# A change to a kernel

A Trainium2 kernel in Tile for eight cores. Each change is traced through the code before it is run; then its result is given, and at the end why.

## The inputs

From the reference program:

~~~python
kernel_name = 'mk_macaron_d1_jaxref_r8_867f2d'
_drawn_inputs = setup_float32
def setup_float32(seed: int=0):
    np.random.seed(seed)
    _w = jnp.asarray
    def _L0_attn_setup():
        import jax, jax.numpy as jnp
        import numpy as np
        B, L, D = (2, 256, 128)
        H, HD = (16, 64)
        LD = 32
        key = jax.random.key(0)
        ks = jax.random.split(key, 6)
        s = lambda fan_in: 1.0 / np.sqrt(fan_in)
        x_bld = jax.random.normal(ks[0], (B, L, D), dtype=jnp.float32)
        Wq = jax.random.normal(ks[1], (D, H, HD), dtype=jnp.float32) * s(D)
        Wkv_down = jax.random.normal(ks[2], (D, LD), dtype=jnp.float32) * s(D)
        Wk_up = jax.random.normal(ks[3], (LD, H, HD), dtype=jnp.float32) * s(LD)
        Wv_up = jax.random.normal(ks[4], (LD, H, HD), dtype=jnp.float32) * s(LD)
        Wout = jax.random.normal(ks[5], (H, HD, D), dtype=jnp.float32) * s(H * HD)
        return {'x_bld': x_bld, 'Wq': Wq, 'Wkv_down': Wkv_down, 'Wk_up': Wk_up, 'Wv_up': Wv_up, 'Wout': Wout}
    _L0_attn_in = _L0_attn_setup()
    def _L0_ffn_setup():
        import jax, jax.numpy as jnp
        import numpy as np
        INT4_QMAX = 7.0
        def simulate_quantize_int4(w):
            scale = jnp.max(jnp.abs(w)) / INT4_QMAX
            q = jnp.clip(jnp.round(w / scale), -8.0, 7.0)
            return q * scale
        key = jax.random.key(0)
        k_x, k_w, k_bias, k_a, k_b = jax.random.split(key, 5)
        d_in, features, rank = (128, 128, 16)
        x = jax.random.normal(k_x, (4, 1024, d_in), dtype=jnp.float32)
        kernel = jax.random.normal(k_w, (d_in, features), dtype=jnp.float32)
        bias = jax.random.normal(k_bias, (features,), dtype=jnp.float32)
        a = jax.random.normal(k_a, (d_in, rank), dtype=jnp.float32) * (1.0 / np.sqrt(d_in))
        b = jax.random.normal(k_b, (rank, features), dtype=jnp.float32) * 0.01
        return {'x': x, 'kernel': kernel, 'bias': bias, 'a': a, 'b': b}
    _L0_ffn_in = _L0_ffn_setup()
    _d = {'L0_attn_x_bld': _L0_attn_in['x_bld'], 'L0_attn_Wq': _L0_attn_in['Wq'], 'L0_attn_Wkv_down': _L0_attn_in['Wkv_down'], 'L0_attn_Wk_up': _L0_attn_in['Wk_up'], 'L0_attn_Wv_up': _L0_attn_in['Wv_up'], 'L0_attn_Wout': _L0_attn_in['Wout'], 'L0_ffn_kernel': _L0_ffn_in['kernel'], 'L0_ffn_bias': _L0_ffn_in['bias'], 'L0_ffn_a': _L0_ffn_in['a'], 'L0_ffn_b': _L0_ffn_in['b']}
    _x0 = _d['L0_attn_x_bld']
    _d['L0_attn_x_bld'] = jax.random.normal(jax.random.fold_in(jax.random.key(0), 1), (16, 512, 128), dtype=_x0.dtype)
    del _x0
    return _d
def setup_float32(seed=0):
    import zlib
    import numpy as np
    out = dict(_drawn_inputs(seed))
    spreads = {}
    factors = {'L0_ffn_a': 8.0, 'L0_ffn_b': 8.0}
    for name, (base, spread) in spreads.items():
        noise = np.random.default_rng([zlib.crc32(name.encode()), seed]).standard_normal(out[name].shape)
        drawn = base * np.exp(spread * noise) if base else spread * noise
        out[name] = jnp.asarray(drawn.astype(out[name].dtype))
    for name, factor in factors.items():
        out[name] = (out[name] * factor).astype(out[name].dtype)
    return out
def setup_inputs():
    return {k: jnp.asarray(v).astype(jnp.bfloat16) for k, v in setup_float32(0).items()}
~~~

## The kernel

This version passes the check below.

~~~python
import concourse.bass as bass
from concourse import mybir
from concourse.libnrt import PhysicalAddress, get_dma_mask_from_physical, logical_to_physical_core_id
BF = mybir.dt.bfloat16
F32 = mybir.dt.float32
ALU = mybir.AluOpType
ACTF = mybir.ActivationFunctionType
AX = mybir.AxisListType
NT = 8
MAGIC = 12582912.0
R7 = 0.14285714924335479736328125
def input_shard_spec():
    return {"L0_attn_x_bld": (("core_a", "core_b", "hbm"), None, None)}
def kernel(tc, ins, outs):
    nc = tc.nc
    out = outs[0]
    x = ins["L0_attn_x_bld"]
    Wq, Wkv = ins["L0_attn_Wq"], ins["L0_attn_Wkv_down"]
    Wk, Wv, Wo = ins["L0_attn_Wk_up"], ins["L0_attn_Wv_up"], ins["L0_attn_Wout"]
    kern, bias, la, lb = ins["L0_ffn_kernel"], ins["L0_ffn_bias"], ins["L0_ffn_a"], ins["L0_ffn_b"]
    V, S, G, PE = nc.vector, nc.scalar, nc.gpsimd, nc.tensor
    with tc.sbuf_pool(name="cst", bufs=1) as cst, \
         tc.sbuf_pool(name="wk", bufs=5) as wk, \
         tc.sbuf_pool(name="pp", bufs=6) as pp, \
         tc.sbuf_pool(name="fb", bufs=2) as fb, \
         tc.psum_pool(name="ps", bufs=2) as ps, \
         tc.psum_pool(name="py", bufs=2) as py, \
         tc.psum_pool(name="pm", bufs=2) as pm:
        def m_tile(shape, dt, name):
            return pm.tile(shape, dt, name=name, tag="m")
        x_sb = cst.tile([128, NT, 128], BF, name="x_sb")
        xv = x.rearrange("b (t p) d -> p (b t) d", p=128)
        kern_sb = cst.tile([128, 128], BF, name="kern_sb")
        wq_sb = cst.tile([128, 8, 128], BF, name="wq_sb")
        wk_sb = cst.tile([32, 8, 128], BF, name="wk_sb")
        a_sb = cst.tile([128, 16], BF, name="a_sb")
        b_sb = cst.tile([16, 128], BF, name="b_sb")
        wkv_sb = cst.tile([128, 32], BF, name="wkv_sb")
        bias_bc = cst.tile([128, 128], BF, name="bias_bc")
        wv_sb = cst.tile([32, 8, 128], BF, name="wv_sb")
        wo_sb = cst.tile([128, 8, 128], BF, name="wo_sb")
        nc.sync.dma_start(out=kern_sb[:], in_=kern[:, :])
        S.dma_start(out=x_sb[:, 0:4, :], in_=xv[:, 0:4, :])
        nc.sync.dma_start(out=a_sb[:], in_=la[:, :])
        S.dma_start(out=wk_sb[:], in_=Wk.rearrange("c (p two) k -> c p (two k)", two=2))
        S.preload_act_table_set("natural_log_exp_and_others")
        nc.sync.dma_start(out=b_sb[:], in_=lb[:, :])
        nc.sync.dma_start(out=wq_sb[:], in_=Wq.rearrange("d (p two) k -> d p (two k)", two=2))
        nc.sync.dma_start(out=wkv_sb[:], in_=Wkv[:, :])
        nc.sync.dma_start(out=bias_bc[:], in_=bias.rearrange("(o f) -> o f", o=1).to_broadcast((128, 128)))
        nc.sync.dma_start(out=x_sb[:, 4:8, :], in_=xv[:, 4:8, :])
        nc.sync.dma_start(out=wv_sb[:], in_=Wv.rearrange("c (p two) k -> c p (two k)", two=2))
        nc.sync.dma_start(out=wo_sb[:], in_=Wo.rearrange("(p two) k o -> (two k) p o", two=2))
        ones = cst.tile([128, 128], BF, name="ones")
        ident = cst.tile([128, 128], BF, name="ident")
        cen = cst.tile([128, 128], BF, name="cen")
        wkT = cst.tile([128, 8, 2, 32], BF, name="wkT")
        wkvZ = cst.tile([128, 640], BF, name="wkvZ")
        eps = cst.tile([128, 1], F32, name="eps")
        mhalf = cst.tile([128, 4], F32, name="mhalf")
        v1 = cst.tile([128, NT, 33], BF, name="v1")
        wvT = cst.tile([128, 8, 128], BF, name="wvT")
        recv = cst.tile([128, 8, NT, 128], BF, name="recv")
        warm = cst.tile([128, 512], BF, name="warm")
        recvx = cst.tile([128, 8, NT, 128], BF, name="recvx")
        recvf = cst.tile([1, 8, 1], F32, name="recvf")
        V.memset(warm[:], 0.0)
        V.memset(ones[:], 1.0)
        G.memset(cen[:], -1.0 / 128)
        G.affine_select(out=ident[:], in_=ones[:], pattern=[[-1, 128]], base=0, channel_multiplier=1,
                        compare_op=ALU.is_equal, fill=0.0)
        G.affine_select(out=cen[:], in_=cen[:], pattern=[[-1, 128]], base=0, channel_multiplier=1,
                        compare_op=ALU.not_equal, fill=127.0 / 128)
        V.memset(wkT[:], 0.0)
        V.memset(wkvZ[:], 0.0)
        V.memset(eps[:], 1e-5)
        V.memset(v1[:], 1.0)
        V.memset(mhalf[:], -0.5)
        G.memset(wvT[:], 0.0)
        G.memset(recvf[:], 0.0)
        x1 = cst.tile([128, NT, 128], BF, name="x1")
        xpb = cst.tile([128, NT, 128], F32, name="xpb")
        x1nT = cst.tile([128, NT, 128], BF, name="x1nT")
        xT = cst.tile([128, NT, 128], BF, name="xT")
        latZ = cst.tile([128, NT, 4, 128], BF, name="latZ")
        lat4 = cst.tile([128, NT, 128], BF, name="lat4")
        wkv4 = cst.tile([128, 4, 32], BF, name="wkv4")
        V.memset(latZ[:, 2:4, :, :], 0.0)
        G.memset(latZ[:, 4:8, :, :], 0.0)
        qT = cst.tile([128, 2, 4, 512], BF, name="qT")
        r_all = cst.tile([128, NT, 16], F32, name="r_all")
        weff = cst.tile([128, 128], BF, name="weff")
        wc = cst.tile([128, 128], BF, name="wc")
        hb = cst.tile([128, 128], BF, name="hb")
        wqk = cst.tile([128, 4, 128], BF, name="wqk")
        wvo = cst.tile([128, 4, 128], BF, name="wvo")
        yn_all = cst.tile([128, NT, 4, 4, 32], BF, name="yn_all")
        def small(n):
            return cst.tile([128, 1], F32, name=n)
        def warm_up(n, cols=512):
            pz = py.tile([128, 512], F32, name="pz", tag="y")
            for _ in range(n):
                PE.matmul(pz[:, 0:cols], warm[:, 0:128], warm[:, 0:cols], start=True, stop=True)
        def stats(src, n, mv):
            st = wk.tile([128, 4, 6], F32, name="st")
            for i in range(n):
                V.bn_stats(out=st[:, i, :], in_=src[:, i, :])
            for i in range(n):
                V.bn_aggr(out=mv[:, i, :], in_=st[:, i, :])
        def rstd(mv, n, on_act):
            ve = wk.tile([128, 4], F32, name="ve")
            rs = wk.tile([128, 4], F32, name="rs")
            if on_act:
                S.activation(ve[:, 0:n], mv[:, 0:n, 1], ACTF.Ln, bias=eps[:])
                S.activation(rs[:, 0:n], ve[:, 0:n], ACTF.Exp, scale=-0.5)
            else:
                G.tensor_scalar(out=ve[:, 0:n], in0=mv[:, 0:n, 1], scalar1=1e-5, scalar2=None, op0=ALU.add)
                G.tensor_tensor(out=rs[:, 0:n], in0=ve[:, 0:n], in1=mhalf[:, 0:n], op=ALU.pow)
            return rs
        def new_mv():
            return wk.tile([128, 4, 2], F32, name="mv")
        def norm(src, mv, rs, i, dst):
            V.tensor_scalar(out=dst, in0=src, scalar1=mv[:, i, 0:1], scalar2=rs[:, i:i + 1],
                            op0=ALU.subtract, op1=ALU.mult)
        def ffn_psum(t, w, xt):
            pf = m_tile([128, 128], F32, "pf")
            PE.matmul(pf[:], xt, w[:], start=True, stop=True)
            return pf
        def put_x1(t, pf, rs):
            V.scalar_tensor_tensor(out=x1[:, t, :], in0=pf[:], scalar=rs, in1=xpb[:, t, :], op0=ALU.mult, op1=ALU.add)
        def q_half(t, h):
            pq = m_tile([128, 2, 128], F32, "pq")
            for i in range(2):
                PE.matmul(pq[:, i, :], wqk[:, 2 * h + i, :], x1nT[:, t, :], start=True, stop=True, skip_group_check=True)
            return pq
        def lat_half(t, h, pool=None):
            pl = m_tile([128, 2, 128], F32, "pl") if pool is None else pool.tile([128, 2, 128], F32, name="pl", tag="y")
            for i in range(2):
                j = 2 * h + i
                PE.matmul(pl[:, i, :], wkvZ[:, j * 128:j * 128 + 128], x1nT[:, t, :], start=True, stop=True,
                          skip_group_check=True)
            return pl
        def v_proj(t):
            pvv = m_tile([128, 32], F32, "pvv")
            PE.matmul(pvv[:], x1nT[:, t, :], wkv_sb[:], start=True, stop=True)
            V.tensor_copy(v1[:, t, 0:32], pvv[:])
        def q_cols(t):
            return qT[:, t // 4, :, (t % 4) * 128:(t % 4) * 128 + 128]
        def bias_add(t0, n):
            G.tensor_tensor(out=xpb[:, t0:t0 + n, :], in0=x_sb[:, t0:t0 + n, :],
                            in1=hb[:].unsqueeze(1).to_broadcast((128, n, 128)), op=ALU.add)
        def front1(t0):
            yield
            ts = slice(t0, t0 + 2)
            c0 = (t0 - 4) * 128
            pf = m_tile([128, 2, 128], F32, "pf2")
            for i in range(2):
                PE.matmul(pf[:, i, :], xT[:, t0 + i, :], wc[:], start=(i == 0), stop=(i == 1), skip_group_check=True)
            for i in range(2):
                put_x1(t0 + i, pf[:, i, :], state["rs4"][:, t0 - 4 + i:t0 - 3 + i])
            if t0 == 6:
                send(5, recvx[:], x1[:])
            yield
            mv = new_mv()
            stats(x1[:, ts, :], 2, mv)
            yield
            rs = rstd(mv, 2, False)
            yield
            xn = wk.tile([128, 2, 128], BF, name="xn4")
            for i in range(2):
                norm(x1[:, t0 + i, :], mv, rs, i, xn[:, i, :])
            yield
            pt2 = m_tile([128, 2, 128], BF, "pt2")
            for i in range(2):
                PE.transpose(pt2[:, i, :], xn[:, i, :], ident[:])
            V.tensor_copy(x1nT[:, ts, :], pt2[:])
            yield
            xf = x1nT[:, ts, :].rearrange("p t c -> p (t c)")
            pl = m_tile([128, 320], F32, "pl4")
            PE.matmul(pl[:, 0:256], wkv4[:].rearrange("p r c -> p (r c)"), xf, start=True, stop=False, skip_group_check=True)
            for i in range(2):
                PE.matmul(pl[:, 256 + 32 * i:288 + 32 * i], x1nT[:, t0 + i, :], wkv_sb[:], start=False, stop=(i == 1),
                          skip_group_check=True)
            V.tensor_copy(lat4[:, ts, :], pl[:, 0:256].rearrange("p (t c) -> p t c", t=2))
            V.tensor_copy(v1[:, ts, 0:32], pl[:, 256:320].rearrange("p (t c) -> p t c", t=2))
            for j in range(4):
                nc.sync.dma_start(out=latZ[32 * j:32 * j + 32, ts, j, :], in_=lat4[32 * j:32 * j + 32, ts, :])
            for g in range(4):
                yield
                pq = m_tile([128, 256], F32, "pq4")
                PE.matmul(pq[:], wqk[:, g, :], xf, start=True, stop=True)
                V.tensor_copy(qT[:, 1, g, c0:c0 + 256], pq[:])
        def y_half(t, h):
            pt = m_tile([128, 2, 128], BF, "pty")
            for g in range(2):
                PE.transpose(pt[:, g, :], yn_all[:, t, 2 * h + g, :, :].rearrange("p a c -> p (a c)"), ident[:])
            return pt
        def first_half(t):
            state["ynT7"] = ynT = cst.tile([128, 1, 4, 128], BF, name="ynT7")
            yield
            V.tensor_copy(ynT[:, 0, 0:2, :], y_half(t, 0)[:])
        def last_tail(t):
            ynT = state["ynT7"]
            yield
            po = m_tile([128, 128], F32, "pox")
            for g in range(2):
                PE.matmul(po[:], ynT[:, 0, g, :], wvo[:, g, :], start=(g == 0), stop=False)
            pt = y_half(t, 1)
            check_ok()
            V.tensor_copy(ynT[:, 0, 2:4, :], pt[:])
            check_send()
            for g in range(2, 4):
                PE.matmul(po[:], ynT[:, 0, g, :], wvo[:, g, :], start=(g == 0), stop=(g == 3))
            x2 = wk.tile([128, 1, 128], BF, name="x2")
            V.tensor_tensor(out=x2[:, 0, :], in0=po[:], in1=x1[:, t, :], op=ALU.add)
            mv = new_mv()
            stats(x2, 1, mv)
            x2b = wk.tile([128, 2, 128], F32, name="x2b")
            G.tensor_tensor(out=x2b[:, 0, :], in0=x2[:, 0, :], in1=hb[:], op=ALU.add)
            pt3 = m_tile([128, 128], BF, "pt3")
            PE.transpose(pt3[:], x2[:, 0, :], ident[:])
            xT3 = wk.tile([128, 2, 128], BF, name="xT3")
            S.copy(xT3[:, 0, :], pt3[:])
            std = wk.tile([128, 1], F32, name="std")
            S.activation(std[:], mv[:, 0, 1:2], ACTF.Sqrt, bias=eps[:])
            rs = wk.tile([128, 4], F32, name="rs")
            V.reciprocal(rs[:, 0:1], std[:])
            pf = m_tile([128, 128], F32, "pf3")
            PE.matmul(pf[:], xT3[:, 0, :], wc[:], start=True, stop=True)
            V.scalar_tensor_tensor(out=recv[:, 0, t, :], in0=pf[:], scalar=rs[:, 0:1], in1=x2b[:, 0, :],
                                   op0=ALU.mult, op1=ALU.add)
        def arms():
            for arm in tc.SwitchCoreId([mybir.EngineType.Pool, mybir.EngineType.SP], n=128):
                rank = arm.logical % 8
                yield arm, rank, [logical_to_physical_core_id(arm.logical - rank + r, trn_type="TRN2") for r in range(8)]
        def send(i, dst, src):
            for arm, rank, phys in arms():
                if rank:
                    pa = PhysicalAddress.from_phys(phys[0])
                    cc.remote_dma(dst[:, rank], src, remote_sem=cc.sems[i], pid=pa.pnc, routing_id=pa.rid,
                                  dma_engine_mask=get_dma_mask_from_physical(phys[rank], phys[0]))
                elif i == 5:
                    cc.wait_entry_barrier(synchronizes=[dst])
                elif i == 6:
                    G.tensor_copy(dst[:, 0], src)
        def take(i, phys, dst):
            total = sum(bin(get_dma_mask_from_physical(phys[r], phys[0])).count("1") for r in range(1, 8))
            cc.wait_inc(cc.sems[i], total, acquire=[dst[:, 1:8]])
        def store(i, ts):
            for arm, rank, phys in arms():
                if rank == 0:
                    take(i, phys, recv[:, :, ts[0]:ts[-1] + 1, :])
                    for t in ts:
                        nc.sync.dma_start(out=ov[:, :, t, :], in_=recv[:, :, t, :])
        def check_ok():
            ok = cst.tile([128, NT, 16], F32, name="ok")
            okb = cst.tile([128, 128], BF, name="okb")
            state["okb"] = okb
            V.tensor_scalar(out=ok[:], in0=r_all[:], scalar1=1e-20, scalar2=1e20, op0=ALU.max, op1=ALU.min)
            V.tensor_tensor(out=okb[:], in0=ok[:].rearrange("p t h -> p (t h)"),
                            in1=r_all[:].rearrange("p t h -> p (t h)"), op=ALU.is_equal)
        def check_send():
            pn = py.tile([1, 128], F32, name="pn", tag="y")
            PE.matmul(pn[:], ones[:, 0:1], state["okb"][:], start=True, stop=True)
            low = cst.tile([1, 1], F32, name="low")
            V.tensor_reduce(out=low[:], in_=pn[:], axis=AX.X, op=ALU.min)
            flag = cst.tile([1, 1], F32, name="flag")
            V.tensor_scalar(out=flag[:], in0=low[:], scalar1=127.5, scalar2=None, op0=ALU.is_lt)
            send(6, recvf[:], flag[:])
        def tail(ts):
            n, t0 = len(ts), ts[0]
            ynT = wk.tile([128, 2, 4, 128], BF, name="ynT")
            for k, t in enumerate(ts):
                yield
                pt = m_tile([128, 4, 128], BF, "pty")
                for g in range(4):
                    PE.transpose(pt[:, g, :], yn_all[:, t, g, :, :].rearrange("p a c -> p (a c)"), ident[:])
                V.tensor_copy(ynT[:, k, :, :], pt[:])
            for k, t in enumerate(ts):
                yield
                if k == 0:
                    po = m_tile([128, 2, 128], F32, "pox")
                for g in range(4):
                    PE.matmul(po[:, k, :], ynT[:, k, g, :], wvo[:, g, :], start=(g == 0), stop=(g == 3),
                              skip_group_check=True)
            x2 = wk.tile([128, 2, 128], BF, name="x2")
            V.tensor_tensor(out=x2[:, 0:n, :], in0=po[:, 0:n, :], in1=x1[:, t0:t0 + n, :], op=ALU.add)
            mv = new_mv()
            stats(x2, n, mv)
            x2b = wk.tile([128, 2, 128], F32, name="x2b")
            hbb = hb[:].unsqueeze(1).to_broadcast((128, n, 128))
            if n == 2:
                rs = rstd(mv, n, False)
            if t0 != 2:
                G.tensor_tensor(out=x2b[:, 0:n, :], in0=x2[:, 0:n, :], in1=hbb, op=ALU.add)
            yield
            if t0 == 2:
                G.tensor_tensor(out=x2b[:, 0:n, :], in0=x2[:, 0:n, :], in1=hbb, op=ALU.add)
            pt3 = m_tile([128, 2, 128], BF, "pt3")
            for k in range(n):
                PE.transpose(pt3[:, k, :], x2[:, k, :], ident[:])
            xT3 = wk.tile([128, 2, 128], BF, name="xT3")
            V.tensor_copy(xT3[:, 0:n, :], pt3[:, 0:n, :])
            yield
            if n == 1:
                rs = rstd(mv, n, True)
            pf = m_tile([128, 2, 128], F32, "pf3")
            for k in range(n):
                PE.matmul(pf[:, k, :], xT3[:, k, :], wc[:], start=True, stop=True, skip_group_check=True)
            for k, t in enumerate(ts):
                V.scalar_tensor_tensor(out=recv[:, 0, t, :], in0=pf[:, k, :], scalar=rs[:, k:k + 1], in1=x2b[:, k, :],
                                       op0=ALU.mult, op1=ALU.add)
            send(t0 // 2, recv[:, :, t0:t0 + n, :], recv[:, 0, t0:t0 + n, :])
            if t0 == 6:
                return
            yield
            store(t0 // 2, ts)
        chunks = []
        for t in range(NT):
            for jp in range(2):
                kbs = list(range(t % 4))
                kbs.insert(1 if t == NT - 1 and jp == 1 else len(kbs), t % 4)
                for i, kb in enumerate(kbs):
                    chunks.append((t // 4, t % 4, jp, kb, i == 0, i == len(kbs) - 1))
        state = {}
        def emit_S(c, before_exp=None, after_mm=None):
            b, qt, jp, kb, first, last = c
            s = ps.tile([128, 4, 2, 128], F32, name="s")
            for j in range(4):
                PE.matmul(s[:, j, :, :], latZ[:, b * 4 + kb, j, :],
                          qT[:, b, jp * 2:jp * 2 + 2, qt * 128:qt * 128 + 128], start=True, stop=True,
                          skip_group_check=True)
            if after_mm:
                after_mm()
            if before_exp:
                before_exp()
            p = pp.tile([128, 4, 2, 128], BF, name="p")
            S.activation(p[:], s[:], ACTF.Exp, scale=0.125)
            if kb == qt:
                G.affine_select(out=p[:], in_=p[:], pattern=[[0, 8], [1, 128]], base=0, channel_multiplier=-1,
                                compare_op=ALU.is_ge, fill=0.0)
            return p
        def emit_AV(c, p):
            b, qt, jp, kb, first, last = c
            t = b * 4 + qt
            if first:
                state["y", t, jp] = py.tile([128, 2, 4, 33], F32, name="y")
            y, yn = state["y", t, jp], yn_all[:, t, :, :, :]
            for g in range(2):
                for j in range(4):
                    PE.matmul(y[:, g, j, :], p[:, j, g, :], v1[:, b * 4 + kb, :],
                              start=first and g == 0 and j == 0, stop=last and g == 1 and j == 3,
                              skip_group_check=True)
            if last:
                rr = r_all[:, t, jp * 8:jp * 8 + 8].rearrange("p (g j) -> p g j", g=2)
                V.reciprocal(rr, y[:, :, :, 32])
                V.tensor_tensor(out=yn[:, jp * 2:jp * 2 + 2, :, :], in0=y[:, :, :, 0:32],
                                in1=rr.unsqueeze(3).to_broadcast((128, 2, 4, 32)), op=ALU.mult)
                if jp == 0 and t == 7:
                    add("t7a", first_half(t))
                if jp == 1:
                    if t in (1, 3, 5):
                        add("t%d" % t, tail((t - 1, t)))
                    elif t >= 6:
                        add("t%d" % t, tail((t,)) if t == 6 else last_tail(t))
        early = {4: "f2"}
        table = {
            3: "f2 f2", 4: "f2 f3", 6: "f3", 7: "f3", 8: "f3 f4", 9: "f4", 10: "f3 f4", 11: "f3 w", 12: "f4 f6", 13: "f4 f6",
            14: "f6 t1", 15: "f4 f4", 16: "f4 t1 f6", 17: "f4 f4", 18: "f6", 19: "w", 20: "f6", 21: "f6 w",
            22: "f6", 23: "f6", 24: "f6", 25: "t1", 26: "t1", 27: "t3", 28: "t3", 29: "t3", 30: "t1 t3", 31: "t5",
            32: "t1", 33: "t5 t3", 34: "t5 t3", 35: "t5", 36: "t6 t1", 37: "t5 t6", 38: "t5 t6", 39: "t3", 40: "t7a", 41: "t5 t6", 42: "t7",
        }
        tasks = {}
        def run(name):
            if next(tasks[name], False) is False:
                del tasks[name]
        def add(name, gen):
            tasks[name] = gen
            next(gen)
        ov = out.rearrange("(r b) (t p) d -> p r (b t) d", r=8, p=128)
        with tc.collective(replica_groups=[list(range(8))], shared_outs=[recv[:], recvx[:], recvf[:]], sems=7) as cc:
          with tc.manual_schedule(engines={mybir.EngineType.PE, mybir.EngineType.Activation, mybir.EngineType.DVE,
                                           mybir.EngineType.SP, mybir.EngineType.Pool}):
            amax = cst.tile([128, 1], BF, name="amax")
            warm_up(4)
            warm_up(1, 256)
            V.tensor_reduce(out=amax[:], in_=kern_sb[:], axis=AX.X, op=ALU.max, apply_absolute_value=True)
            pa = m_tile([1, 128], BF, "pa")
            PE.transpose(pa[:], amax[:], ident[:])
            gmax = cst.tile([1, 1], BF, name="gmax")
            V.tensor_reduce(out=gmax[:], in_=pa[:], axis=AX.X, op=ALU.max)
            warm_up(1)
            pg = m_tile([128, 1], F32, "pg")
            PE.matmul(pg[:], ones[0:1, :], gmax[:], start=True, stop=True)
            pat = m_tile([16, 128], BF, "pat")
            PE.transpose(pat[:], a_sb[:], ident[:])
            aT = cst.tile([16, 128], BF, name="aT")
            S.mul(aT[:], pat[:], 0.5)
            pk = ps.tile([128, 8, 32], BF, name="pk", tag="s")
            for i in range(8):
                PE.transpose(pk[:, i, :], wk_sb[:, i, :], ident[0:32, 0:32])
            S.copy(wkT[0:64, :, 0, :], pk[0:64, :, :])
            S.copy(wkT[64:128, :, 1, :], pk[64:128, :, :])
            ptx = m_tile([128, 3, 128], BF, "ptx3")
            for i in range(1, 4):
                PE.transpose(ptx[:, i - 1, :], x_sb[:, i, :], ident[:])
            warm_up(2, 256)
            rg, gm, s0, e0, e1, scale = small("rg"), small("gm"), small("s0"), small("e0"), small("e1"), small("scale")
            rinv, d0, d1, nd, hs = small("rinv"), small("d0"), small("d1"), small("nd"), small("hs")
            q0 = cst.tile([128, 128], F32, name="q0")
            q1 = cst.tile([128, 128], F32, name="q1")
            V.tensor_copy(gm[:], pg[:])
            V.reciprocal(rg[:], pg[:])
            V.tensor_scalar(out=s0[:], in0=gm[:], scalar1=R7, scalar2=None, op0=ALU.mult)
            V.tensor_scalar(out=rinv[:], in0=rg[:], scalar1=7.0, scalar2=None, op0=ALU.mult)
            V.scalar_tensor_tensor(out=e0[:], in0=s0[:], scalar=-8.0, in1=gm[:], op0=ALU.mult, op1=ALU.add)
            V.tensor_scalar(out=q0[:], in0=kern_sb[:], scalar1=rinv[:], scalar2=384.0, op0=ALU.mult, op1=ALU.add)
            V.tensor_tensor(out=e1[:], in0=e0[:], in1=s0[:], op=ALU.add)
            mv0 = new_mv()
            stats(x_sb[:, 0:1, :], 1, mv0)
            rs0 = rstd(mv0, 1, True)
            S.mul(hb[:], bias_bc[:], 0.5)
            xn0 = cst.tile([128, 128], BF, name="xn0")
            G.tensor_scalar(out=xn0[:], in0=x_sb[:, 0, :], scalar1=mv0[:, 0, 0:1], scalar2=rs0[:, 0:1],
                            op0=ALU.subtract, op1=ALU.mult)
            bias_add(0, 1)
            bias_add(1, 3)
            S.copy(xT[:, 1:4, :], ptx[:])
            wqT = cst.tile([128, 8, 128], BF, name="wqT")
            for half in range(2):
                pt = ps.tile([128, 4, 128], BF, name="ptq", tag="s")
                for i in range(4):
                    PE.transpose(pt[:, i, :], wq_sb[:, half * 4 + i, :], ident[:])
                S.copy(wqT[:, half * 4:half * 4 + 4, :], pt[:])
            V.scalar_tensor_tensor(out=scale[:], in0=e1[:], scalar=R7, in1=s0[:], op0=ALU.mult, op1=ALU.add)
            V.tensor_scalar(out=q0[:], in0=q0[:], scalar1=-384.0, scalar2=None, op0=ALU.add)
            V.scalar_tensor_tensor(out=d0[:], in0=scale[:], scalar=-8.0, in1=gm[:], op0=ALU.mult, op1=ALU.add)
            V.tensor_scalar(out=hs[:], in0=scale[:], scalar1=0.5, scalar2=None, op0=ALU.mult)
            V.tensor_tensor(out=d1[:], in0=d0[:], in1=scale[:], op=ALU.add)
            V.tensor_tensor(out=nd[:], in0=d1[:], in1=rg[:], op=ALU.mult)
            V.scalar_tensor_tensor(out=q1[:], in0=q0[:], scalar=nd[:], in1=q0[:], op0=ALU.mult, op1=ALU.add)
            warm_up(1, 256)
            pt0 = m_tile([128, 128], BF, "pt0")
            PE.transpose(pt0[:], xn0[:], ident[:])
            S.copy(xT[:, 0, :], pt0[:])
            pab = m_tile([128, 128], F32, "pab")
            PE.matmul(pab[:], aT[:], b_sb[:], start=True, stop=True)
            V.tensor_scalar(out=q1[:], in0=q1[:], scalar1=MAGIC, scalar2=-MAGIC, op0=ALU.add, op1=ALU.add)
            V.tensor_scalar(out=q1[:], in0=q1[:], scalar1=-8.0, scalar2=7.0, op0=ALU.max, op1=ALU.min)
            pw = ps.tile([128, 8, 64], F32, name="pw", tag="s")
            for i in range(8):
                PE.matmul(pw[:, i, :], wqT[:, i, :], wkT[:, i, :, :], start=(i == 0), stop=(i == 7), skip_group_check=True)
            S.copy(wqk[:], pw[:].rearrange("p (g i) c -> p g (i c)", g=4))
            V.scalar_tensor_tensor(out=weff[:], in0=q1[:], scalar=hs[:], in1=pab[:], op0=ALU.mult, op1=ALU.add)
            warm_up(2, 128)
            pf0 = ffn_psum(0, weff, xT[:, 0, :])
            pc = m_tile([128, 128], F32, "pc")
            PE.matmul(pc[:], cen[:], weff[:], start=True, stop=True)
            warm_up(3, 256)
            S.copy(wc[:], pc[:])
            def wv_heads(par):
                pv = m_tile([128, 4, 32], BF, "pv")
                for k in range(4):
                    PE.transpose(pv[:, k, :], wv_sb[:, 2 * k + par, :], ident[0:32, 0:32])
                return pv
            def wv_copy(copy, pv, par):
                for hh in range(2):
                    copy(wvT[hh * 64:hh * 64 + 64, par::2, par * 64 + hh * 32:par * 64 + hh * 32 + 32],
                         pv[hh * 64:hh * 64 + 64, :, :])
            pv0 = wv_heads(0)
            mv1, mva, mvb, mv2, mvc = (cst.tile([128, 4, 2], F32, name="mvh%d" % i) for i in range(5))
            st1, st2, stc = (cst.tile([128, 4, 6], F32, name="sth%d" % i) for i in range(3))
            mv4 = cst.tile([128, 4, 2], F32, name="mv4")
            st4 = cst.tile([128, 4, 6], F32, name="st4")
            xn2 = cst.tile([128, 4, 128], BF, name="xn2")
            V.bn_stats(out=st1[:, 0, :], in_=x_sb[:, 1, :])
            V.bn_stats(out=st1[:, 1, :], in_=x_sb[:, 2, :])
            V.tensor_tensor(out=x1[:, 0, :], in0=pf0[:], in1=xpb[:, 0, :], op=ALU.add)
            V.tensor_copy(wkvZ[:].rearrange("p (r z) -> p r z", z=160)[:, :, 0:32],
                          wkv_sb[:].unsqueeze(1).to_broadcast((128, 4, 32)))
            V.bn_stats(out=st2[:, 0, :], in_=x1[:, 0, :])
            V.tensor_copy(wkv4[:], wkv_sb[:].unsqueeze(1).to_broadcast((128, 4, 32)))
            V.bn_aggr(out=mva[:, 0, :], in_=st2[:, 0, :])
            V.bn_stats(out=st1[:, 2, :], in_=x_sb[:, 3, :])
            for i in range(3):
                V.bn_aggr(out=mv1[:, i, :], in_=st1[:, i, :])
            V.bn_stats(out=st4[:, 0, :], in_=x_sb[:, 4, :])
            rsa = rstd(mva, 1, True)
            rs1 = rstd(mv1, 3, True)
            wv_copy(S.copy, pv0, 0)
            pf = py.tile([128, 3, 128], F32, name="pf123", tag="y")
            for i in range(3):
                PE.matmul(pf[:, i, :], xT[:, 1 + i, :], wc[:], start=(i == 0), stop=(i == 2), skip_group_check=True)
            ptx4 = ps.tile([128, 4, 128], BF, name="ptx4", tag="s")
            for i in range(4):
                PE.transpose(ptx4[:, i, :], x_sb[:, 4 + i, :], ident[:])
            warm_up(3, 256)
            norm(x1[:, 0, :], mva, rsa, 0, xn2[:, 0, :])
            put_x1(1, pf[:, 0, :], rs1[:, 0:1])
            V.bn_stats(out=st4[:, 1, :], in_=x_sb[:, 5, :])
            V.bn_stats(out=stc[:, 0, :], in_=x1[:, 1, :])
            V.bn_aggr(out=mvb[:, 0, :], in_=stc[:, 0, :])
            pt2 = m_tile([128, 128], BF, "pt2")
            PE.transpose(pt2[:], xn2[:, 0, :], ident[:])
            warm_up(2, 256)
            S.copy(x1nT[:, 0, :], pt2[:])
            pls = ps.tile([128, 2, 4, 128], F32, name="pls", tag="s")
            pqs = [m_tile([128, 2, 128], F32, "pqs") for _ in range(2)]
            def lat0(h):
                for i in range(2):
                    j = 2 * h + i
                    PE.matmul(pls[:, h, i, :], wkvZ[:, j * 128:j * 128 + 128], x1nT[:, 0, :],
                              start=(i == 0), stop=(i == 1), skip_group_check=True)
            def q0(h):
                for i in range(2):
                    PE.matmul(pqs[h][:, i, :], wqk[:, 2 * h + i, :], x1nT[:, 0, :], start=(i == 0), stop=(i == 1),
                              skip_group_check=True)
            S.copy(xT[:, 4:6, :], ptx4[:, 0:2, :])
            q0(0)
            S.copy(xT[:, 6:8, :], ptx4[:, 2:4, :])
            lat0(0)
            lat0(1)
            q0(1)
            warm_up(3, 256)
            S.copy(q_cols(0)[:, 0:2, :], pqs[0][:])
            V.tensor_copy(latZ[:, 0, 2:4, :], pls[:, 1, 0:2, :])
            S.copy(latZ[:, 0, 0:2, :], pls[:, 0, 0:2, :])
            V.tensor_copy(q_cols(0)[:, 2:4, :], pqs[1][:])
            rsb = rstd(mvb, 1, True)
            put_x1(2, pf[:, 1, :], rs1[:, 1:2])
            norm(x1[:, 1, :], mvb, rsb, 0, xn2[:, 1, :])
            stats(x1[:, 2:3, :], 1, mv2)
            rs2 = rstd(mv2, 1, False)
            p_0 = emit_S(chunks[0])
            pt2 = py.tile([128, 128], BF, name="pt2b", tag="y")
            PE.transpose(pt2[:], xn2[:, 1, :], ident[:])
            V.tensor_copy(x1nT[:, 1, :], pt2[:])
            pqh = []
            p_1 = emit_S(chunks[1], lambda: S.copy(q_cols(1)[:, 0:2, :], pqh[0][:]),
                         lambda: pqh.extend(q_half(1, h) for h in range(2)))
            put_x1(3, pf[:, 2, :], rs1[:, 2:3])
            pls = [lat_half(1, h, py) for h in range(2)]
            V.tensor_copy(latZ[:, 1, 0:2, :], pls[0][:])
            V.tensor_copy(latZ[:, 1, 2:4, :], pls[1][:])
            V.bn_stats(out=stc[:, 1, :], in_=x1[:, 3, :])
            norm(x1[:, 2, :], mv2, rs2, 0, xn2[:, 2, :])
            V.bn_aggr(out=mvc[:, 0, :], in_=stc[:, 1, :])
            rsc = rstd(mvc, 1, False)
            def make_wvo():
                yield
                wv_copy(V.tensor_copy, wv_heads(1), 1)
                for h in range(2):
                    yield
                    po = m_tile([128, 2, 128], F32, "po")
                    for i in range(4):
                        PE.matmul(po[:, i // 2, :], wvT[:, 4 * h + i, :], wo_sb[:, 4 * h + i, :], start=(i == 0),
                                  stop=(i == 3), skip_group_check=True)
                    V.tensor_copy(wvo[:, 2 * h:2 * h + 2, :], po[:])
            def front0(t):
                if t == 3:
                    yield
                    norm(x1[:, t, :], mvc, rsc, 0, xn2[:, t, :])
                    yield
                    pt2 = m_tile([128, 128], BF, "pt2")
                    PE.transpose(pt2[:], xn2[:, t, :], ident[:])
                    V.tensor_copy(x1nT[:, t, :], pt2[:])
                yield
                pl = m_tile([128, 128], F32, "pl3")
                PE.matmul(pl[:], wkv4[:].rearrange("p r c -> p (r c)"), x1nT[:, t, :], start=True, stop=True)
                V.tensor_copy(lat4[:, t, :], pl[:])
                for j in range(4):
                    nc.sync.dma_start(out=latZ[32 * j:32 * j + 32, t, j, :], in_=lat4[32 * j:32 * j + 32, t, :])
                for h in range(2):
                    yield
                    V.tensor_copy(q_cols(t)[:, 2 * h:2 * h + 2, :], q_half(t, h)[:])
                yield
                v_proj(t)
            add("f2", front0(2))
            add("f3", front0(3))
            add("f4", front1(4))
            add("f6", front1(6))
            add("w", make_wvo())
            pend = [(chunks[0], p_0), (chunks[1], p_1)]
            LAG = 3
            for i, c in enumerate(chunks):
                if i < 2:
                    continue
                p = emit_S(c)
                pend.append((c, p))
                if i == 2:
                    V.tensor_copy(q_cols(1)[:, 2:4, :], pqh[1][:])
                    v_proj(0)
                    v_proj(1)
                if i == 3:
                    pt2 = m_tile([128, 128], BF, "pt2")
                    PE.transpose(pt2[:], xn2[:, 2, :], ident[:])
                    V.tensor_copy(x1nT[:, 2, :], pt2[:])
                for name in early.get(i, "").split():
                    run(name)
                if i == 6:
                    for k in range(2, 4):
                        V.bn_stats(out=st4[:, k, :], in_=x_sb[:, 4 + k, :])
                    for k in range(4):
                        V.bn_aggr(out=mv4[:, k, :], in_=st4[:, k, :])
                    state["rs4"] = rstd(mv4, 4, False)
                if i == 4:
                    bias_add(4, 2)
                if i == 10:
                    bias_add(6, 2)
                if len(pend) > LAG:
                    emit_AV(*pend.pop(0))
                for name in table.get(i, "").split():
                    run(name)
            while pend:
                i += 1
                if len(pend) == 3:
                    warm_up(1, 512)
                if len(pend) == 1:
                    S.preload_act_table_set("sqrt_and_others")
                emit_AV(*pend.pop(0))
                for name in table.get(i, "").split():
                    run(name)
            while tasks:
                run(next(iter(tasks)))
            send(4, recv[:, :, 7, :], recv[:, 0, 7, :])
            G.tensor_copy(recvx[:, 0, :, :], x1[:])
            for arm, rank, phys in arms():
                if rank == 0:
                    take(3, phys, recv[:, :, 6, :])
                    nc.sync.dma_start(out=ov[:, :, 6, :], in_=recv[:, :, 6, :])
                    nc.sync.dma_start(out=ov[:, 0, 7, :], in_=recv[:, 0, 7, :])
                    take(5, phys, recvx[:])
                    take(6, phys, recvf[:])
                    take(4, phys, recv[:, :, 7, :])
                    nc.sync.dma_start(out=ov[:, 1:8, 7, :], in_=recv[:, 1:8, 7, :])
            anyf = cst.tile([1, 1], mybir.dt.int32, name="anyf")
            V.tensor_reduce(out=anyf[:], in_=recvf[:], axis=AX.XY, op=ALU.max)
        def safe_attention():
            xv1 = recvx[:].rearrange("p r (b t) d -> p (r b) t d", b=2)
            fv = out.rearrange("b (t p) d -> p b t d", p=128)
            with tc.For_i(0, 16, 1) as bi:
                xb = fb.tile([128, 4, 128], BF, name="xb")
                V.tensor_copy(xb[:].unsqueeze(1), xv1[:, bass.ds(bi, 1), :, :])
                mv = new_mv()
                stats(xb, 4, mv)
                rs = rstd(mv, 4, False)
                fo = fb.tile([128, 4, 128], BF, name="fo")
                for t in range(4):
                    xn = fb.tile([128, 128], BF, name="xn")
                    norm(xb[:, t, :], mv, rs, t, xn[:])
                    pt = m_tile([128, 128], BF, "ptn")
                    PE.transpose(pt[:], xn[:], ident[:])
                    V.tensor_copy(x1nT[:, t, :], pt[:])
                    for h in range(2):
                        V.tensor_copy(q_cols(t)[:, 2 * h:2 * h + 2, :], q_half(t, h)[:])
                        V.tensor_copy(latZ[:, t, 2 * h:2 * h + 2, :], lat_half(t, h)[:])
                    v_proj(t)
                for t in range(4):
                    for h in range(16):
                        g, j = h // 4, h % 4
                        sp = ps.tile([128, 4, 128], F32, name="sp", tag="s")
                        PE.matmul(sp[:], q_cols(t)[:, g, :], latZ[:, 0:4, j, :], start=True, stop=True)
                        sc = fb.tile([128, 512], F32, name="sc")
                        S.mul(sc[:], sp[:].rearrange("p k c -> p (k c)"), 0.125)
                        G.affine_select(out=sc[:], in_=sc[:], pattern=[[-1, 512]], base=128 * t, channel_multiplier=1,
                                        compare_op=ALU.is_ge, fill=-3.3895313892515355e38)
                        nm = fb.tile([128, 1], F32, name="nm")
                        V.tensor_reduce(out=nm[:], in_=sc[:], axis=AX.X, op=ALU.max, negate=True)
                        pr = fb.tile([128, 4, 128], BF, name="pr")
                        S.activation(pr[:].rearrange("p k c -> p (k c)"), sc[:], ACTF.Exp, bias=nm[:])
                        pt = m_tile([128, 4, 128], BF, "ptp")
                        for k in range(4):
                            PE.transpose(pt[:, k, :], pr[:, k, :], ident[:])
                        prT = fb.tile([128, 4, 128], BF, name="prT")
                        V.tensor_copy(prT[:], pt[:])
                        yp = py.tile([128, 33], F32, name="yp", tag="y")
                        for k in range(4):
                            PE.matmul(yp[:], prT[:, k, :], v1[:, k, :], start=(k == 0), stop=(k == 3))
                        rd = fb.tile([128, 1], F32, name="rd")
                        V.reciprocal(rd[:], yp[:, 32:33])
                        V.tensor_scalar(out=yn_all[:, t, g, j, :], in0=yp[:, 0:32], scalar1=rd[:], scalar2=None, op0=ALU.mult)
                    pt = m_tile([128, 4, 128], BF, "pty")
                    for g in range(4):
                        PE.transpose(pt[:, g, :], yn_all[:, t, g, :, :].rearrange("p a c -> p (a c)"), ident[:])
                    ynT = fb.tile([128, 4, 128], BF, name="ynTf")
                    V.tensor_copy(ynT[:], pt[:])
                    po = m_tile([128, 128], F32, "pof")
                    for g in range(4):
                        PE.matmul(po[:], ynT[:, g, :], wvo[:, g, :], start=(g == 0), stop=(g == 3))
                    x2 = fb.tile([128, 1, 128], BF, name="x2f")
                    V.tensor_tensor(out=x2[:, 0, :], in0=po[:], in1=xb[:, t, :], op=ALU.add)
                    mv2 = new_mv()
                    stats(x2, 1, mv2)
                    rs2 = rstd(mv2, 1, False)
                    x2b = fb.tile([128, 128], F32, name="x2bf")
                    G.tensor_tensor(out=x2b[:], in0=x2[:, 0, :], in1=hb[:], op=ALU.add)
                    pt3 = m_tile([128, 128], BF, "pt3f")
                    PE.transpose(pt3[:], x2[:, 0, :], ident[:])
                    xT3 = fb.tile([128, 128], BF, name="xT3f")
                    V.tensor_copy(xT3[:], pt3[:])
                    pf = m_tile([128, 128], F32, "pff")
                    PE.matmul(pf[:], xT3[:], wc[:], start=True, stop=True)
                    V.scalar_tensor_tensor(out=fo[:, t, :], in0=pf[:], scalar=rs2[:, 0:1], in1=x2b[:], op0=ALU.mult, op1=ALU.add)
                nc.sync.dma_start(out=fv[:, bass.ds(bi, 1), :, :], in_=fo[:].unsqueeze(1))
        fr = nc.values_load(anyf[:], min_val=0, max_val=1)
        with tc.If(fr > 0, preferred_fallthrough_block=False):
            safe_attention()
~~~

## The check

Each version is built for the chip and then run in the instruction-level simulator with its race detector on. The run must end, and the outputs must be finite and agree with the reference within bounds. A version can fail by a data race, a semaphore race, a deadlock, NaN or inf, wrong values, a read of memory that it has not written, or a refusal by the build. The simulator fills memory that was never written with NaN and refuses most reads of bytes that still belong to an earlier tile. Tile gives a tile its slot at its first write; tiles of one tag take their slots in the order in which the code first writes them, while other ready work may be reordered; a deadlock over slots is found when the kernel is built.

## Change 1, to the kernel above

~~~diff
--- before.py
+++ after.py
@@ -199,14 +199,18 @@
             state["ynT7"] = ynT = cst.tile([128, 1, 4, 128], BF, name="ynT7")
             yield
             V.tensor_copy(ynT[:, 0, 0:2, :], y_half(t, 0)[:])
+            check_clamp(slice(0, 120))
+            check_same(slice(0, 120))
         def last_tail(t):
             ynT = state["ynT7"]
             yield
-            po = m_tile([128, 128], F32, "pox")
+            po = py.tile([128, 128], F32, name="pox7", tag="y")
             for g in range(2):
                 PE.matmul(po[:], ynT[:, 0, g, :], wvo[:, g, :], start=(g == 0), stop=False)
             pt = y_half(t, 1)
-            check_ok()
+            check_clamp(slice(120, 128))
+            run("t6")
+            check_same(slice(120, 128))
             V.tensor_copy(ynT[:, 0, 2:4, :], pt[:])
             check_send()
             for g in range(2, 4):
@@ -252,16 +256,16 @@
                     take(i, phys, recv[:, :, ts[0]:ts[-1] + 1, :])
                     for t in ts:
                         nc.sync.dma_start(out=ov[:, :, t, :], in_=recv[:, :, t, :])
-        def check_ok():
-            ok = cst.tile([128, NT, 16], F32, name="ok")
-            okb = cst.tile([128, 128], BF, name="okb")
-            state["okb"] = okb
-            V.tensor_scalar(out=ok[:], in0=r_all[:], scalar1=1e-20, scalar2=1e20, op0=ALU.max, op1=ALU.min)
-            V.tensor_tensor(out=okb[:], in0=ok[:].rearrange("p t h -> p (t h)"),
-                            in1=r_all[:].rearrange("p t h -> p (t h)"), op=ALU.is_equal)
+        ok = cst.tile([128, 128], F32, name="ok")
+        okb = cst.tile([128, 128], BF, name="okb")
+        r_flat = r_all[:].rearrange("p t h -> p (t h)")
+        def check_clamp(cs):
+            V.tensor_scalar(out=ok[:, cs], in0=r_flat[:, cs], scalar1=1e-20, scalar2=1e20, op0=ALU.max, op1=ALU.min)
+        def check_same(cs):
+            V.tensor_tensor(out=okb[:, cs], in0=ok[:, cs], in1=r_flat[:, cs], op=ALU.is_equal)
         def check_send():
             pn = py.tile([1, 128], F32, name="pn", tag="y")
-            PE.matmul(pn[:], ones[:, 0:1], state["okb"][:], start=True, stop=True)
+            PE.matmul(pn[:], ones[:, 0:1], okb[:], start=True, stop=True)
             low = cst.tile([1, 1], F32, name="low")
             V.tensor_reduce(out=low[:], in_=pn[:], axis=AX.X, op=ALU.min)
             flag = cst.tile([1, 1], F32, name="flag")
@@ -368,7 +372,7 @@
             3: "f2 f2", 4: "f2 f3", 6: "f3", 7: "f3", 8: "f3 f4", 9: "f4", 10: "f3 f4", 11: "f3 w", 12: "f4 f6", 13: "f4 f6",
             14: "f6 t1", 15: "f4 f4", 16: "f4 t1 f6", 17: "f4 f4", 18: "f6", 19: "w", 20: "f6", 21: "f6 w",
             22: "f6", 23: "f6", 24: "f6", 25: "t1", 26: "t1", 27: "t3", 28: "t3", 29: "t3", 30: "t1 t3", 31: "t5",
-            32: "t1", 33: "t5 t3", 34: "t5 t3", 35: "t5", 36: "t6 t1", 37: "t5 t6", 38: "t5 t6", 39: "t3", 40: "t7a", 41: "t5 t6", 42: "t7",
+            32: "t1", 33: "t5 t3", 34: "t5 t3", 35: "t5", 36: "t6 t1", 37: "t5 t6", 38: "t5 t6", 39: "t3 t7a", 41: "t5", 42: "t7",
         }
         tasks = {}
         def run(name):
@@ -504,12 +508,15 @@
             PE.transpose(pt2[:], xn2[:, 0, :], ident[:])
             warm_up(2, 256)
             S.copy(x1nT[:, 0, :], pt2[:])
-            pls = ps.tile([128, 2, 4, 128], F32, name="pls", tag="s")
-            pqs = [m_tile([128, 2, 128], F32, "pqs") for _ in range(2)]
+            pqs, pls = [None] * 2, [None] * 2
+            pls[0] = ps.tile([128, 2, 128], F32, name="pls", tag="s")
+            pqs[1] = ps.tile([128, 2, 128], F32, name="pqs", tag="s")
+            pqs[0] = m_tile([128, 2, 128], F32, "pqs")
+            pls[1] = m_tile([128, 2, 128], F32, "pls")
             def lat0(h):
                 for i in range(2):
                     j = 2 * h + i
-                    PE.matmul(pls[:, h, i, :], wkvZ[:, j * 128:j * 128 + 128], x1nT[:, 0, :],
+                    PE.matmul(pls[h][:, i, :], wkvZ[:, j * 128:j * 128 + 128], x1nT[:, 0, :],
                               start=(i == 0), stop=(i == 1), skip_group_check=True)
             def q0(h):
                 for i in range(2):
@@ -523,8 +530,8 @@
             q0(1)
             warm_up(3, 256)
             S.copy(q_cols(0)[:, 0:2, :], pqs[0][:])
-            V.tensor_copy(latZ[:, 0, 2:4, :], pls[:, 1, 0:2, :])
-            S.copy(latZ[:, 0, 0:2, :], pls[:, 0, 0:2, :])
+            V.tensor_copy(latZ[:, 0, 2:4, :], pls[1][:])
+            S.copy(latZ[:, 0, 0:2, :], pls[0][:])
             V.tensor_copy(q_cols(0)[:, 2:4, :], pqs[1][:])
             rsb = rstd(mvb, 1, True)
             put_x1(2, pf[:, 1, :], rs1[:, 1:2])
@@ -590,7 +597,6 @@
                 if i == 2:
                     V.tensor_copy(q_cols(1)[:, 2:4, :], pqh[1][:])
                     v_proj(0)
-                    v_proj(1)
                 if i == 3:
                     pt2 = m_tile([128, 128], BF, "pt2")
                     PE.transpose(pt2[:], xn2[:, 2, :], ident[:])
@@ -605,6 +611,7 @@
                     state["rs4"] = rstd(mv4, 4, False)
                 if i == 4:
                     bias_add(4, 2)
+                    v_proj(1)
                 if i == 10:
                     bias_add(6, 2)
                 if len(pend) > LAG:
~~~

### Trace

1. Hunks, in order.
 - `first_half` gains `check_clamp(slice(0, 120))` and `check_same(slice(0, 120))` on V.
 - `last_tail` takes `po` from `py`, tag "y", instead of `pm`, tag "m". The single check splits into columns 120:128, with `run("t6")` between its two halves.
 - `check_ok` is replaced by `ok`, `okb` (both [128,128]), `r_flat` and two helpers. `check_send` reads `okb` directly.
 - Table: `t7a` moves from 40 to 39, and the `t6` at 41 goes.
 - Prologue: the one `pls` (tag "s") and two `pqs` (tag "m") become four [128,2,128] tiles, two in "s" and two in "m". `lat0` and the two latZ copies are reindexed.
 - `v_proj(1)` moves from i == 2 to i == 4.

2. Are columns 0:120 of `r_all` complete when `first_half` reads them? Column = t*16 + jp*8 + (g,j), so 0:120 is t = 0..6 plus t = 7, jp = 0. There are 20 chunks per batch, 40 in all: t4 is 20-21, t5 22-25, t6 26-31, t7 jp 0 is 32-35, t7 jp 1 is 36-39. `pend` starts with two entries and LAG is 3, so iteration i emits the AV of chunk i-3: i = 3 emits 0, i = 20 emits 17, i = 39 emits 36. Chunk 35 is emitted at i = 38. There `V.reciprocal(rr, ...)` writes columns 112:120 and `add("t7a", ...)` follows. At i = 39 the task exists and its second step runs on V after that reciprocal, with Tile tracking the dependency. All earlier t are complete. The generator ends and `run` deletes it, and no table entry for `t7a` remains after 39.

3. Columns 120:128 come from chunk 39. The drain loop raises i to 40, 41, 42 and emits 37, 38, 39. At 42 the AV writes 120:128 and `add("t7", last_tail(7))` runs; the table then runs `t7`, which clamps 120:128. The slices 0:120 and 120:128 cover all 128 columns of `okb` before `PE.matmul(pn[:], ones[:, 0:1], okb[:], ...)`. `ok[:, cs]` is written by the clamp over the same slice that `check_same` reads. No unwritten byte is read. `r_flat` is only a view, made before any write of `r_all` and used after them. Operands are SBUF on V with at most two tensors starting at partition 0, so they are legal. The sizes equal the old tiles' sizes.

4. Does `run("t6")` find a live task at the right step? `tail((6,))` is added when chunk 31 is emitted, i = 34, and stops at its first yield. Run at 36: transposes and the ynT copy. Run at 37: `po`, `x2`, stats, `x2b`. Run at 38: `pt3`, `xT3`. The fourth run holds `rstd`, `pf`, the write of `recv[:, 0, 6, :]`, `send(3, ...)` and the `return`. The entry at 41 was that fourth run; now it happens inside `t7` at 42. The key is still in `tasks`, and the nested `del tasks["t6"]` does not touch the outer generator. `t5` still gets its seven runs: 31, 33, 34, 35, 37, 38, 41.

5. ACT tables: `S.preload_act_table_set("sqrt_and_others")` is issued when one entry is pending, at 42, so t6's Ln and Exp now follow it, and `ACTF.Sqrt` comes later still. Would Ln run on the wrong set? The Trainium skill (ScalarE: Activation LUTs) says a missing function silently gives wrong values, but also that a compiler pass puts a load before each activation needing one. That costs table switches of about 2.7 µs each, not correctness. The printed kernel also leans on this: `safe_attention` calls Exp after the sqrt preload with no preload of its own.

6. Slots of "y" at the end: y(7,0) is first written at i = 35 and released after its V reads at 38. y(7,1) is first written at 39. `pz` from `warm_up(1, 512)` at 40 takes y(7,0)'s slot. `pox7` comes in `last_tail` at 42, then `pn`. `pz` has no reader after its matmul; y(7,1) is last read by the reciprocal and multiply of chunk 39's AV, before `last_tail` on V. So `pox7` and `pn` each get one of the two slots, whichever is which. `pox7` stays open over `pn`, but they are different banks, so `pn`'s start does not clear `pox7`'s bits.

7. Slots of "m" in `last_tail`: `pty` from `y_half(t, 1)` is held until `V.tensor_copy(ynT[:, 0, 2:4, :], pt[:])`, which now comes after t6. Meanwhile t6's `pf` needs the other slot. `po` no longer occupies one, and t6's `pt3` was copied at 38, so two live tiles fit two slots. Next come t7's `pt3` and `pf3`, after both are read.
 Wait cycle? PE order: po g 0-1, transposes, t6 pf, pn, po g 2-3. V order: clamp, t6's combine, same, ynT copy, reduce. t6's combine needs pf (PE, ahead of pn) and ACT's `rs`, which needs only `mv` from 37. pn needs `okb`; g 2-3 need the ynT copy; the reduce needs pn. Every edge goes forward, so no cycle.

8. Collective order: `store(2)` at 41, then `send(3)`, `send(6)`, `send(4)`. With `t5` before `t6` in the old entry 41, store(2) already preceded send(3). The `send(3)` source is written by V just before it, and rank 0 does nothing in `send(3)`. Rank 0's wait in store(2) needs only the others' send(2) from 38. Each semaphore keeps its own index, and `take(3)` comes after the loop. No new semaphore race appears.

9. Prologue slots. "s": `ptx4` and then `pls[0]` fill the two; `pw` was read earlier by `S.copy(wqk...)`. PE runs q0(0), lat0(0), lat0(1), q0(1). `pqs[1]`, first written by q0(1), may need `ptx4`'s slot, freed by `S.copy(xT[:, 6:8, :], ptx4[:, 2:4, :])`. That ACT copy depends only on transposes already ahead on PE, and the ACT copies before it need nothing later than `pt2`. "m": `pqs[0]` and `pls[1]` replace `pv0` and `pt2`, both read by earlier ACT copies. No deadlock.

10. Do the first score tiles get slots? `emit_S(chunks[0])` and `emit_S(chunks[1])` need the "s" slots of `pls[0]` (ACT copy) and `pqs[1]` (V copy), both issued before the score matmuls and needing only PE work before them. `q_half(1, h)` needs the "m" slots of `pqs[0]` (ACT) and `pls[1]` (V), likewise ahead.
 Values: `pls[h][:, i, :]` with start on i = 0 clears its bank's bits; i = 1 writes other columns with clear bits, so it overwrites. Each pair has its own slot, so no second start cuts in. Shapes [128,2,128] match `latZ[:, 0, 2:4, :]` and `q_cols(0)[:, 2:4, :]`. The later rebinding of `pls` follows the last call of `lat0`.

11. `v_proj(1)` at i = 4: V.memset set v1 to 1.0, so an early read would give finite wrong values. Who reads `v1[:, 1, :]` first? kb = 1 first occurs in chunk 3 (t1 jp 0, after chunk 2 with kb 0), whose AV is emitted at i = 6. Chunks 0, 1 and 2 use kb = 0, and `v_proj(0)` stays at i = 2, before i = 3. The write at i = 4 precedes every read. Its `pvv` is copied out at once, so "m" sees only a short-lived tile beside `f2`'s.

12. Weighing: no fault was found. The riskiest new accesses are the read of `r_all` columns 0:120 at i = 39, closed by chunk 35's reciprocal at i = 38, and the nested t6 finish with `pty` held, closed by moving `po` to tag "y". What remains is how the builder treats Ln after the sqrt preload, where the skill supports an automatic load. The forecast is that the check passes.

Verdict before the run: it passes the check (chance of passing: 92 in 100).

### Result

The version passed the check.

## Why change 1 passed

A near version deadlocked:

~~~text
concourse.bass_interp.DeadlockException: Deadlock detected!
Tile pf3_2067 (needed by I-2068, InstMatmult from kernel.py::313) is waiting for a slot of tag 'm' of pool 'pm' (bufs=2); all of that tag's slots are held by pox_2056, pty_2059.
If the tiles on a line above must be live at the same time, raise bufs= for their tag or give some of them another tag.
Core 0, ins I-2069, InstTensorScalarPtr from kernel.py::315 deadlocked waiting for instruction I-2068, InstMatmult from kernel.py::313 to complete in instruction I-2069
[cut]
~~~

From that version to this one:

~~~diff
--- before.py
+++ after.py
@@ -205,5 +205,5 @@
             ynT = state["ynT7"]
             yield
-            po = m_tile([128, 128], F32, "pox")
+            po = py.tile([128, 128], F32, name="pox7", tag="y")
             for g in range(2):
                 PE.matmul(po[:], ynT[:, 0, g, :], wvo[:, g, :], start=(g == 0), stop=False)
~~~

The tightest place is `last_tail`. It now calls `run("t6")` between `check_clamp` and `check_same`, while `pt` from `y_half(t, 1)`, a "pty" tile of tag "m", is unread; its reader, `V.tensor_copy(ynT[:, 0, 2:4, :], pt[:])`, comes later on V. The nested step, after its `rstd`, allocates `pf` ("pf3", also tag "m") and then issues the `V.scalar_tensor_tensor` that reads it. Pool `pm` has `bufs=2`.

In the near version `po` was `m_tile([128, 128], F32, "pox")`. Its last matmuls need that same later `ynT` copy, so it could not be released either. The message says so: `pf3_2067` waits for tag 'm', held by `pox_2056` and `pty_2059`, and I-2069 waits for I-2068. That I-2069 is t6's combine, with the `ynT` copy behind it on V, is read from the code.

`po = py.tile(..., name="pox7", tag="y")` leaves one "m" slot for `pf3`. In "y", `pz` has no reader and the last `y` is read on V before `last_tail`, so `pox7` and `pn` both fit. The rule, that a tag's slots must cover the tiles that must be live at the same time, comes from the message and `bufs=2`. Tile found the deadlock while building, so that version gives no program.

The trace in hindsight. The forecast was right. Step 7 decided it: `po` no longer takes an "m" slot, so `pty` and t6's `pf` fit two, and its wait edges run forward. Step 6 checked tag "y". The chunk count in step 2 (chunk 35 at i = 38, chunk 36 at i = 39) and the t6 step count in step 4 recount correctly.

One slip: step 7 says ACT's `rs` "needs only `mv` from 37"; the Ln also reads `eps`, set by `V.memset(eps[:], 1e-5)` at the start, so no edge changes. Step 5 rested on the compiler pass that inserts table loads; the pass in the simulator does not settle that for the chip (not run).

To carry over. When a change runs another task's step while a PSUM tile still awaits its reader, count that tag's unreleased tiles against `bufs`, including any accumulator whose later matmuls sit behind the same pending copy.
